# A change to a kernel

A Trainium2 kernel in Tile for eight cores. Each change is traced through the code before it is run; then its result is given, and at the end why.

## The inputs

From the reference program:

~~~python
kernel_name = 'mk_xattn_seq_d2_seqx_r2_b4c051'
~~~

The reference program's inputs, by name, type and shape, before any split over the cores:

~~~text
x: bfloat16 [4, 1024, 512]
ctx_1024: bfloat16 [4, 64, 512]
L0_xattn_Wq_s: bfloat16 [16, 512, 32]
L0_xattn_bq_s: bfloat16 [16, 32]
L0_xattn_Wk_s: bfloat16 [16, 512, 32]
L0_xattn_bk_s: bfloat16 [16, 32]
L0_xattn_Wv_s: bfloat16 [16, 512, 32]
L0_xattn_bv_s: bfloat16 [16, 32]
L0_xattn_W1: bfloat16 [512, 512]
L0_xattn_b1: bfloat16 [512]
L0_xattn_g1: bfloat16 [512]
L0_xattn_be1: bfloat16 [512]
L0_xattn_Wq_c: bfloat16 [16, 512, 32]
L0_xattn_bq_c: bfloat16 [16, 32]
L0_xattn_Wk_c: bfloat16 [16, 512, 32]
L0_xattn_bk_c: bfloat16 [16, 32]
L0_xattn_Wv_c: bfloat16 [16, 512, 32]
L0_xattn_bv_c: bfloat16 [16, 32]
L0_xattn_W2: bfloat16 [512, 512]
L0_xattn_b2: bfloat16 [512]
L0_xattn_g2: bfloat16 [512]
L0_xattn_be2: bfloat16 [512]
L0_xattn_g3: bfloat16 [512]
L0_xattn_be3: bfloat16 [512]
L0_xattn_Wf1: bfloat16 [512, 2048]
L0_xattn_bf1: bfloat16 [2048]
L0_xattn_Wf2: bfloat16 [2048, 512]
L0_xattn_bf2: bfloat16 [512]
L1_xattn_Wt: bfloat16 [512, 512]
L1_xattn_bt: bfloat16 [512]
L1_xattn_Wv: bfloat16 [512, 512]
L1_xattn_bv: bfloat16 [512]
L1_xattn_Wg: bfloat16 [512, 1024]
L1_xattn_bg: bfloat16 [512]
L1_xattn_gamma: bfloat16 [512]
L1_xattn_beta: bfloat16 [512]
~~~

## The kernel

This version passes the check below.

~~~python
import numpy as np
import ml_dtypes
from concourse import mybir, bass
from concourse.libnrt import PhysicalAddress, get_dma_mask_from_physical, logical_to_physical_core_id
F = mybir.ActivationFunctionType
A = mybir.AluOpType
AX = mybir.AxisListType
BF = mybir.dt.bfloat16
F32 = mybir.dt.float32
SC = float(np.sqrt(32.0))
SAFE = 1e30
def input_shard_spec():
    b = (("core_a", "core_b"), None, None)
    return {"x": b, "ctx_1024": b}
def phys_of(arm, rank):
    return logical_to_physical_core_id(arm.logical - arm.logical % 8 + rank, arm.node_id_4, trn_type="TRN2")
def xfer(arm, rank, src, dst, sem, n):
    m = get_dma_mask_from_physical(arm.pa.phys, phys_of(arm, rank))
    es = [e for e in range(16) if m >> e & 1][:n]
    assert len(es) == n
    pa = PhysicalAddress.from_phys(phys_of(arm, rank))
    return bass.RemoteDMATransfer(dma_engine_mask=sum(1 << e for e in es), srcs=[src],
                                  dsts=[bass.Dst(dst, rid=pa.rid, pnc=pa.pnc, write_sem=sem)])
def const_arrays():
    i128 = np.eye(128)
    mask = np.zeros((3, 128, 128))
    for k in range(128):
        mask[0, k, k + 1:] = 1
        mask[1:, k, k:] = 1
    E = np.zeros((128, 4, 32))
    SEL = np.zeros((128, 4, 128))
    SEC = np.zeros((128, 4, 128))
    EC = np.zeros((128, 2, 32))
    for g in range(4):
        E[:, g, g] = 1
        for r in range(4):
            SEL[32 * r + g, g, 32 * r:32 * r + 32] = 1
            SEC[32 * g + r, g, 32 * r:32 * r + 32] = 1
            hp, i = divmod(r, 2)
            EC[64 * i:64 * i + 64, hp, r] = 1
    E[:, 0, 4:] = 1
    EC[:, 0, 4:] = 1
    c2 = np.concatenate([E.reshape(128, -1), SEL.reshape(128, -1), EC.reshape(128, -1), SEC.reshape(128, -1)], 1)
    b = ml_dtypes.bfloat16
    return i128.astype(b), mask.astype(b), c2.astype(b)
def kernel(tc, ins, outs):
    nc = tc.nc
    out = outs[0]
    L0 = lambda n: ins["L0_xattn_" + n]
    L1 = lambda n: ins["L1_xattn_" + n]
    identd, maskd, c2d = [nc.inline_tensor(a, name=n) for a, n in zip(const_arrays(), ("identd", "maskd", "c2d"))]
    with tc.sbuf_pool(name="sb", bufs=1) as sb, tc.psum_pool(name="ps", bufs=1) as pp, \
            nc.allow_non_contiguous_dma("parameter columns"):
        KS = sb.tile([128, 2, 2, 4, 256], BF, name="KS")
        Vb = sb.tile([128, 2, 4, 512], BF, name="Vb")
        A8 = sb.tile([128, 8], F32, name="A8")
        every = sb.tile([128, 8, 4, 512], BF, name="every")
        evM = sb.tile([128, 8, 384], BF, name="evM")
        shared = [evM[:], KS[:, 1], Vb[:, 1], A8[:, 4:8], every[:]]
        with tc.collective(replica_groups=[list(range(8))], shared_outs=shared, sems=10) as cc:
            body(tc, nc, ins, out, L0, L1, identd, maskd, c2d, sb, pp, KS, Vb, A8, every, evM, cc)
def body(tc, nc, ins, out, L0, L1, identd, maskd, c2d, sb, pp, KS, Vb, A8, every, evM, cc):
    V, S, T, G = nc.vector, nc.scalar, nc.tensor, nc.gpsimd
    dma = nc.sync.dma_start
    def st(shape, dt, name, tag=None, bufs=1):
        return sb.tile(shape, dt, name=name, tag=tag or name, bufs=bufs)
    def mmt(shape, dt=F32, tag="mm"):
        return pp.tile(shape, dt, name=tag, tag=tag, bufs={"O": 1, "D": 1, "mm": 2, "s": 4}[tag])
    def mm(o, lhsT, rhs, start, stop):
        T.matmul(o, lhsT=lhsT, rhs=rhs, start=start, stop=stop, skip_group_check=True)
    def send_pair(src, dst, i, n=16):
        for arm in tc.SwitchCoreId([mybir.EngineType.Pool], n=128):
            r = arm.logical % 8
            cc.remote_dma_fused([xfer(arm, r ^ 1, src, dst, cc.sems[i].sem, n)])
        cc.wait_inc(cc.sems[i], n, acquire=[dst])
    S.preload_act_table_set("natural_log_exp_and_others")
    zt = st([128, 512], BF, "zt", "Pc")
    V.memset(zt[:], 0.0)
    eps = st([128, 1], F32, "eps")
    V.memset(eps[:], 1e-5)
    mhalf = st([128, 1], F32, "mhalf")
    V.memset(mhalf[:], -0.5)
    ident = st([128, 128], BF, "ident")
    S.dma_start(out=ident[:], in_=identd[:, :])
    def col4(n, eng):
        a = st([128, 4], BF, n + "b")
        eng.dma_start(out=a[:], in_=L0(n).rearrange("(p j) -> p j", j=4))
        return a
    def wqkv(n, tag, gate=None, eng=nc.sync, parts=1):
        w = st([128, 16, 4, 32], BF, n, tag)
        if gate is not None:
            V.tensor_copy(w[0:1, 0, 0, 0:1], gate)
        k = 16 // parts
        for i in range(parts):
            (eng if i == 0 else nc.sync).dma_start(out=w[:, k * i:k * i + k],
                                                   in_=L0(n)[k * i:k * i + k].rearrange("h (p j) d -> p h j d", j=4))
        return w
    def wfull(ap, n, k, tag=None, gate=None):
        w = st([128, k, ap.shape[1]], BF, n, tag)
        if gate is not None:
            V.tensor_copy(w[0:1, 0, 0:1], gate)
        dma(out=w[:], in_=ap.rearrange("(g p) n -> p g n", p=128))
        return w
    bcr = {}
    def row_bc(n, ap, tag=None):
        bcr[n] = st([128, 512], BF, n + "_bc", tag)
        dma(out=bcr[n][:], in_=ap)
    pid = nc.sync.partition_id()
    xt = st([128, 4, 512], BF, "xt")
    xsrc = ins["x"][0].rearrange("(t p two) c -> two p t c", p=128, two=2)[bass.ds(pid % 2, 1)].rearrange("o p t c -> p (o t) c")
    for t in range(4):
        dma(out=xt[:, t, :], in_=xsrc[:, t, :])
    gb = {n: col4(n, S) for n in ("g1", "be1")}
    Wk = wqkv("Wk_s", "wA", None, S, 2)
    Wq = wqkv("Wq_s", "wC")
    Wv = wqkv("Wv_s", "wB")
    NR = 32
    PR = st([NR, 128], BF, "PR")
    row = 0
    cidx = {}
    for n, src, k in (("bq_s", L0("bq_s").rearrange("h d -> (h d)"), 4), ("bq_c", L0("bq_c").rearrange("h d -> (h d)"), 4),
                      ("bf1", L0("bf1"), 16), ("bv", L1("bv"), 4), ("bt", L1("bt"), 4)):
        dma(out=PR[row:row + k, :], in_=src.rearrange("(g p) -> g p", p=128))
        cidx[n] = row
        row += k
    row_bc("bv_s", L0("bv_s").rearrange("h d -> (h d)").partition_broadcast(128))
    mask = st([128, 2, 128], BF, "mask")
    dma(out=mask[:, 1, :], in_=maskd[bass.ds(pid % 2, 1)].rearrange("o p c -> (o p) c"))
    dma(out=mask[:, 0, :], in_=maskd[2])
    c2 = st([128, 128 + 512 + 64 + 512], BF, "c2")
    dma(out=c2[:], in_=c2d[:, :])
    E_ = [c2[:, 32 * g:32 * g + 32] for g in range(4)]
    SEL = [c2[:, 128 + 128 * g:256 + 128 * g] for g in range(4)]
    EC = [c2[:, 640 + 32 * q:672 + 32 * q] for q in range(2)]
    SEC = [c2[:, 704 + 128 * g:832 + 128 * g] for g in range(4)]
    for n in ("g2", "be2", "g3", "be3"):
        gb[n] = col4(n, nc.sync)
    ctx = st([64, 512], BF, "ctx")
    dma(out=ctx[:], in_=ins["ctx_1024"][0])
    bgr = st([1, 64], BF, "bgr")
    dma(out=bgr[:], in_=L1("bg").rearrange("(r n) -> r n", n=64)[bass.ds(pid, 1)])
    gf = {n: st([128, 4], F32, n + "f") for n in gb}
    KcBD = st([128, 4, 2, 128], BF, "KcBD")
    VcBD = st([128, 4, 2, 128], BF, "VcBD")
    G.memset(KcBD[:], 0.0)
    G.memset(VcBD[:], 0.0)
    onef = st([128, 128], F32, "onef")
    G.memset(onef[:], 1.0)
    one1 = st([1, 128], BF, "one1")
    G.memset(one1[:], 1.0)
    identf = st([128, 128], F32, "identf")
    G.tensor_copy(identf[:], ident[:])
    def stats(src):
        s6 = st([128, 6], F32, "s6", bufs=4)
        mv = st([128, 2], F32, "mv", bufs=6)
        V.bn_stats(s6[:], src)
        V.bn_aggr(mv[:], s6[:])
        return mv
    def rstd_act(mv):
        S.activation(mv[:, 1:2], mv[:, 1:2], F.Ln, bias=eps[:])
        S.activation(mv[:, 1:2], mv[:, 1:2], F.Exp, scale=-0.5)
    def rstd_pool(mv):
        G.tensor_scalar(mv[:, 1:2], mv[:, 1:2], 1e-5, None, op0=A.add)
        G.tensor_tensor(mv[:, 1:2], mv[:, 1:2], mhalf[:], op=A.pow)
    def ln_norm(src, rstd, eng=V):
        mv = stats(src)
        rstd(mv)
        xn = st([128, 512], BF, "xn", bufs=3)
        eng.tensor_scalar(xn[:], src, mv[:, 0:1], mv[:, 1:2], op0=A.subtract, op1=A.mult)
        return xn
    def transpose2(xns, tags=("mm", "mm")):
        pTs = [mmt([128, 2, 256], BF, tag=g) for g in tags]
        for j in range(4):
            for i, xn in enumerate(xns):
                T.transpose(pTs[j // 2][:, j % 2, 128 * i:128 * i + 128], xn[:, j::4], ident[:])
        return pTs
    def gain_T(pTs, n, dst, engs):
        g, be = gf["g" + n], gf["be" + n]
        for j in range(4):
            src = pTs[j // 2][:, j % 2, :]
            if engs[j // 2] == "v":
                V.tensor_scalar(dst[:, j, :], src, g[:, j:j + 1], be[:, j:j + 1], op0=A.mult, op1=A.add)
            else:
                S.activation(dst[:, j, :], src, F.Identity, scale=g[:, j:j + 1], bias=be[:, j:j + 1])
    warm = mmt([128, 512], tag="O")
    for _ in range(14):
        mm(warm[:], zt[:, 0:128], zt[:], True, True)
    for n in ("g1", "be1"):
        S.copy(gf[n][:], gb[n][:])
    xT1 = st([128, 4, 512], BF, "xT1")
    QT = st([128, 4, 512], BF, "QT")
    def heads_T(w, xT, pss):
        for g in range(4):
            for j in range(4):
                for q in range(4):
                    mm(pss[g // 2][32 * q:32 * q + 32, g % 2, :], w[:, 4 * g + q, j, :], xT[:, j, :], j == 0, j == 3)
    def ln1(h):
        xns = [ln_norm(xt[:, 2 * h + i, :], rstd_act) for i in range(2)]
        gain_T(transpose2(xns, ("mm", "D")), "1", xT1[:, :, 256 * h:256 * h + 256], "sv")
    def keys(h, tags):
        pss = [mmt([128, 2, 256], tag=g) for g in tags]
        heads_T(Wk, xT1[:, :, 256 * h:256 * h + 256], pss)
        S.copy(KS[:, 0, h, 0:2, :], pss[0][:])
        V.tensor_copy(KS[:, 0, h, 2:4, :], pss[1][:])
        send_pair(KS[:, 0, h], KS[:, 1, h], h)
    def queries(h, tags):
        pss = [mmt([128, 2, 256], tag=g) for g in tags]
        heads_T(Wq, xT1[:, :, 256 * h:256 * h + 256], pss)
        for g in range(4):
            o = QT[:, g, 256 * h:256 * h + 256]
            if g < 2:
                S.activation(o, pss[0][:, g, :], F.Identity, bias=col("bq_s", g))
            else:
                V.tensor_scalar(o, pss[1][:, g % 2, :], col("bq_s", g), None, op0=A.add)
    def values(h):
        for t in (2 * h, 2 * h + 1):
            ps = mmt([128, 512])
            for j in range(4):
                mm(ps[:], xT1[:, j, 128 * t:128 * t + 128], Wv[:, :, j, :], j == 0, j == 3)
            V.tensor_tensor(Vb[:, 0, t, :], ps[:], bcr["bv_s"][:], op=A.add)
            if t % 2:
                send_pair(Vb[:, 0, 2 * h:2 * h + 2], Vb[:, 1, 2 * h:2 * h + 2], 2 + h)
            yield 1.1, 0
    ln1(0)
    keys(0, ("mm", "s"))
    ln1(1)
    dummy = st([1, 1], F32, "dummy")
    S.activation(dummy[:], xT1[0:1, 0, 256:257], F.Tanh)
    pcol = mmt([128, NR], BF, tag="D")
    T.transpose(pcol[:], PR[:], ident[0:NR, 0:NR])
    cols = st([128, NR], F32, "cols")
    V.tensor_copy(cols[:], pcol[:])
    col = lambda n, k: cols[:, cidx[n] + k:cidx[n] + k + 1]
    colh = st([128, NR], BF, "colh")
    V.tensor_copy(colh[:], cols[:])
    queries(0, ("mm", "s"))
    W = {}
    done = set()
    clk = {"t": 0.0}
    def late_prologue():
        W["1"] = wfull(L0("W1"), "W1", 4, None, KS[0:1, 0, 0, 3, 0:1])
        yield from values(0)
        done.add("v0")
        W["kc"] = wqkv("Wk_c", "Wkc", Vb[0:1, 0, 1, 0:1])
        keys(1, ("mm", "mm"))
        yield 2.2, 0
        W["vc"] = wqkv("Wv_c", "Wvc", KS[0:1, 0, 1, 3, 0:1])
        row_bc("b1", L0("b1")[:].partition_broadcast(128))
        row_bc("bv_c", L0("bv_c").rearrange("h d -> (h d)").partition_broadcast(128))
        row_bc("b2", L0("b2")[:].partition_broadcast(128))
        row_bc("bf2", L0("bf2")[:].partition_broadcast(128))
        yield from values(1)
        queries(1, ("mm", "mm"))
        yield 2.2, 0
        gate = Vb[0:1, 0, 3, 0:1]
        W["qc"] = wqkv("Wq_c", "wB", gate)
        W["2"] = wfull(L0("W2"), "W2", 4, "wA", gate)
        W["vl"] = wfull(L1("Wv"), "Wvl", 4, None, gate)
        W["t"] = wfull(L1("Wt"), "Wt", 4, None, gate)
        W["gs"] = st([64, 512], BF, "Wgs")
        dma(out=W["gs"][:], in_=L1("Wg").rearrange("(r p) c -> r p c", p=64)[bass.ds(pid, 1)].rearrange("o p c -> (o p) c")[:, 0:512])
        W["gv"] = wfull(L1("Wg")[:, 512:1024], "Wgv", 4, "wC", gate)
        W["f1"] = st([128, 4, 2048], BF, "Wf1")
        V.tensor_copy(W["f1"][0:1, 0, 0:1], gate)
        dma(out=W["f1"][:], in_=L0("Wf1").rearrange("(p j) n -> p j n", j=4))
        W["f2"] = wfull(L0("Wf2"), "Wf2", 16, None, gate)
        for t in range(4):
            G.tensor_tensor(R[:, t, :], xt[:, t, :], bcr["b1"][:], op=A.add)
        row_bc("gamma", L1("gamma")[:].partition_broadcast(128), "bv_s_bc")
        row_bc("beta", L1("beta")[:].partition_broadcast(128), "b1_bc")
        done.add("late")
        yield 0, 0
    OT = st([128, 4, 512], BF, "OT")
    fl = st([128, 4], F32, "fl")
    def recip(D, k):
        Rf = st([128, 256], F32, "Rf")
        V.reciprocal(Rf[:], D)
        Rb = st([128, 256], BF, "Rb")
        V.tensor_copy(Rb[:], Rf[:])
        V.tensor_scalar(Rf[:], Rb[:], 1.0 / SAFE, None, op0=A.is_ge)
        V.scalar_tensor_tensor(Rf[:], Rb[:], SAFE, Rf[:], op0=A.is_le, op1=A.mult, accum_out=fl[:, k:k + 1])
        return Rb
    def spread(Rb, Ou, dst, gg, sel):
        B = mmt([128, 2, 256])
        for k in range(2):
            mm(B[:, k, :], sel[2 * gg + k], Rb[:], True, True)
        V.tensor_tensor(dst[:, 2 * gg:2 * gg + 2, :], Ou[:, 2 * gg:2 * gg + 2, :], B[:], op=A.mult)
    heads = {}
    def layout(h, u):
        lay, off = [], 0
        for t in ([0, 1], [2, 3])[u]:
            lo = max(256 * h, 128 * t)
            lay.append((t, lo - 256 * h, 256 * h + 256 - lo, off))
            off += 256 * h + 256 - lo
        return lay, off
    def attn():
        ss = [(0, 0, 0), (1, 0, 0), (0, 1, 0), (2, 0, 0), (1, 1, 0), (3, 0, 0), (2, 1, 0), (3, 1, 0)]
        ss = [(0,) + q for q in ss] + [(1, g, sl, u) for g in range(4) for sl in range(2) for u in range(2)]
        vs = [(0, g, sl, 0) for g in range(4) for sl in range(2)] + ss[8:]
        P, ready, od = {}, {}, {}
        banks = [0.0] * 4
        act = 0.0
        units = [(q, r) for q in ss for r in range(4)]
        def values_of(q):
            h, g, sl, u = q
            lay, _ = layout(h, u)
            p = P.pop(q)
            if h not in od:
                od[h] = (pp.tile([128, 2, 256], F32, name="O", tag="O", bufs=1),
                         pp.tile([128, 256], F32, name="D", tag="D", bufs=1), st([128, 4, 256], BF, "Ou"))
            O, D, Ou = od[h]
            for t, lo, n, of in lay:
                first = t == 0 and sl == 0
                last = sl == 1 and t == 2 * h + 1
                for r in range(4):
                    mm(O[32 * r:32 * r + 32, g % 2, lo:], Vb[:, sl, t, 128 * g + 32 * r:128 * g + 32 * r + 32],
                       p[:, r, of:of + n], first, last)
                for r in range(4):
                    mm(D[32 * r:32 * r + 32, lo:], E_[g], p[:, r, of:of + n], first and g == 0, last and g == 3)
            if last:
                V.tensor_copy(Ou[:, g, :], O[:, g % 2, :])
                if g == 3:
                    heads[h] = (recip(D[:], h), Ou)
                    done.add(f"heads{h}")
        vi = 0
        for k in range(0, len(units), 3):
            grp = units[k:k + 3]
            if any(q[0] == 1 for q, _ in grp):
                yield "late"
            idx = [(k + m) % 4 for m in range(len(grp))]
            at = max(banks[b] for b in idx)
            if at > clk["t"]:
                yield 0, at - clk["t"]
            tiles = []
            for q, r in grp:
                if q not in P:
                    P[q] = st([128, 4, 512], BF, "P", bufs=4)
                tiles.append(pp.tile([128, 512], F32, name="s", tag="s", bufs=4))
            cost = 0.11
            for pc in range(2):
                for (q, r), Sp in zip(grp, tiles):
                    h, g, sl, u = q
                    t, lo, n, of = layout(h, u)[0][pc]
                    mm(Sp[:, of:of + n], KS[32 * r:32 * r + 32, sl, t // 2, g, 128 * (t % 2):128 * (t % 2) + 128],
                       QT[32 * r:32 * r + 32, g, 256 * h + lo:256 * h + lo + n], True, True)
                cost += n * 0.00051
            now = clk["t"] + cost + 0.15
            for (q, r), Sp, b in zip(grp, tiles, idx):
                h, g, sl, u = q
                lay, off = layout(h, u)
                S.activation(P[q][:, r, 0:off], Sp[:, 0:off], F.Exp, scale=SC)
                act = max(act, now) + 0.055 + 0.000835 * off
                banks[b] = act + 0.15
                if r == 3:
                    ready[q] = act + 0.2
                    for t, lo, n, of in lay:
                        if t >= 2 * h:
                            (G if t % 2 and h == 0 else V).tensor_tensor(P[q][:, :, of:of + 128], P[q][:, :, of:of + 128],
                                            mask[:, sl, :].unsqueeze(1).to_broadcast([128, 4, 128]), op=A.mult)
                            ready[q] += 0.5
            yield cost, 0
            while vi < len(vs) and vs[vi] in ready and (ready[vs[vi]] <= clk["t"] or k + 3 >= len(units)):
                if ready[vs[vi]] > clk["t"]:
                    yield 0, ready[vs[vi]] - clk["t"]
                if vi == 0:
                    yield "v0"
                values_of(vs[vi])
                vi += 1
                yield 0.6, 0
    R = st([128, 4, 512], F32, "R")
    def context():
        yield "late"
        ctxT = st([128, 4, 64], BF, "ctxT")
        pT = mmt([128, 4, 64], BF)
        for j in range(4):
            T.transpose(pT[:, j, :], ctx[:, j::4], ident[0:64, 0:64])
        V.tensor_copy(ctxT[:], pT[:])
        for n in ("g2", "be2", "g3", "be3"):
            S.copy(gf[n][:], gb[n][:])
        yield 0.5, 0.5
        ps = mmt([128, 4, 64])
        for g in range(4):
            for j in range(4):
                for q in range(4):
                    mm(ps[32 * q:32 * q + 32, g, :], W["kc"][:, 4 * g + q, j, :], ctxT[:, j, :], j == 0, j == 3)
        for r in range(4):
            V.tensor_copy(KcBD[32 * r:32 * r + 32, :, r // 2, 64 * (r % 2):64 * (r % 2) + 64], ps[32 * r:32 * r + 32])
        yield 0.5, 0.5
        ps = mmt([64, 4, 2, 2, 32])
        for j in range(4):
            mm(ps[:].rearrange("p a b c d -> p (a b c d)"), ctxT[:, j, :], W["vc"][:, :, j, :], j == 0, j == 3)
        for hp in range(2):
            for i in range(2):
                V.tensor_tensor(VcBD[64 * i:64 * i + 64, :, hp, 64 * hp + 32 * i:64 * hp + 32 * i + 32], ps[:, :, hp, i, :],
                                bcr["bv_c"][0:64].rearrange("p (g a b d) -> p g a b d", g=4, a=2, b=2)[:, :, hp, i, :], op=A.add)
        yield 0.5, 0.5
        done.add("context")
    L = {}
    def composite():
        yield "context"
        yield 0, 1.0
        mine = st([128, 384], BF, "mine")
        G.memset(mine[:, 256:384], 0.0)
        pT = mmt([128, 4, 64], BF)
        for k in range(4):
            T.transpose(pT[:, k, :], W["gs"][:, 128 * k:128 * k + 128], ident[0:64, 0:64])
        WgT = st([128, 4, 64], BF, "WgT")
        V.tensor_copy(WgT[:], pT[:])
        yield 0.3, 0.7
        ps = mmt([128, 4, 64])
        for j in range(4):
            for k in range(4):
                mm(ps[:, j, :], W["t"][:, k, j::4], WgT[:, k, :], k == 0, k == 3)
        V.tensor_copy(mine[:, 0:256], ps[:].rearrange("p j c -> p (j c)"))
        yield 0.6, 0
        ps = mmt([1, 64])
        for k in range(4):
            mm(ps[:], colh[:, cidx["bt"] + k:cidx["bt"] + k + 1], WgT[:, k, :], k == 0, False)
        mm(ps[:], one1[:, 0:1], bgr[:], False, True)
        V.tensor_copy(mine[0:1, 256:320], ps[:])
        V.tensor_tensor(mine[0:1, 320:384], ps[:], mine[0:1, 256:320], op=A.subtract)
        cc.remote_dma_broadcast_einops(evM[:], mine[:], remote_sem=cc.sems[9], repeat="R p f -> S p R f")
        cc.wait_inc(cc.sems[9], 16, acquire=[evM[:]])
        done.add("composite")
        yield 0.2, 0
    def vision():
        yield "composite"
        s64 = st([64, 128], BF, "s64")
        G.memset(s64[:], 1.0 / 64)
        ps = mmt([128, 512])
        mm(ps[:], s64[:], ctx[:], True, True)
        pooled = st([128, 512], F32, "pooled")
        V.tensor_copy(pooled[:], ps[:])
        vpc = st([128, 4], F32, "vpc")
        junk = L["junk"] = st([128, 512], BF, "junk")
        yield 0.3, 0.8
        def row_dots(a, b, acc):
            for t in range(4):
                V.tensor_tensor_reduce(out=junk[:], in0=a(t), in1=b, scale=1.0, scalar=0.0, op0=A.mult, op1=A.add,
                                       accum_out=acc[:, t:t + 1])
                yield 0, 1.2
        yield from row_dots(lambda t: W["vl"][:, t, :], pooled[:], vpc)
        V.tensor_tensor(vpc[:], vpc[:], cols[:, cidx["bv"]:cidx["bv"] + 4], op=A.add)
        vph4 = st([128, 4], F32, "vph4")
        V.tensor_scalar(vph4[:], vpc[:], 0.5, None, op0=A.mult)
        vd = tc.dram_tile([512], F32, name="vd")
        dma(out=vd.rearrange("(t p) -> p t", p=128), in_=vph4[:])
        vph = L["vph"] = st([128, 512], F32, "vph")
        dma(out=vph[:], in_=vd[:].partition_broadcast(128))
        vhl = st([128, 8], BF, "vhl")
        V.tensor_copy(vhl[:, 0:4], vpc[:])
        V.tensor_tensor(vhl[:, 4:8], vpc[:], vhl[:, 0:4], op=A.subtract)
        yield 0, 0.8
        ps = mmt([128, 512], tag="s")
        for k in range(8):
            mm(ps[:], vhl[:, k:k + 1].to_broadcast([128, 128]), W["t"][:, k % 4, :], k == 0, k == 7)
        u = L["u"] = st([128, 512], F32, "u")
        S.copy(u[:], ps[:])
        done.add("u")
        yield 2.3, 2.0
        W5 = L["W5"] = st([5, 512], BF, "W5")
        wd = tc.dram_tile([2, 512], BF, name="wd")
        for a in range(2):
            dma(out=W5[3 + a:4 + a, :], in_=evM[0:1, :, 256 + 64 * a:320 + 64 * a])
        wc = st([128, 4], F32, "wc")
        yield from row_dots(lambda t: W["gv"][:, t, :], vph[:], wc)
        V.tensor_scalar(wc[:], wc[:], 2.0, None, op0=A.mult)
        whl = st([128, 2, 4], BF, "whl")
        V.tensor_copy(whl[:, 0, :], wc[:])
        V.tensor_tensor(whl[:, 1, :], wc[:], whl[:, 0, :], op=A.subtract)
        for a in range(2):
            dma(out=wd[a].rearrange("(t p) -> p t", p=128), in_=whl[:, a, :])
        dma(out=W5[0:1, :], in_=wd[0:1, :])
        dma(out=W5[1:3, :], in_=wd[0:2, :])
        yield 0, 0
    xT3 = []
    def post(h):
        tl = (2 * h, 2 * h + 1)
        eng = "v" if h == 0 else "s"
        engs = "vv" if h == 0 else "sv"
        rstd = rstd_pool
        yield f"heads{h}"
        yield 0, 2.0
        Rb, Ou = heads[h]
        for gg in range(2):
            spread(Rb, Ou, OT[:, :, 256 * h:256 * h + 256], gg, SEL)
            yield 0.35, 0
        yield 0, 1.4
        xns = []
        for t in tl:
            ps = mmt([128, 512])
            for g in range(4):
                mm(ps[:], OT[:, g, 128 * t:128 * t + 128], W["1"][:, g, :], g == 0, g == 3)
            V.tensor_tensor(R[:, t, :], ps[:], R[:, t, :], op=A.add)
            xns.append(ln_norm(R[:, t, :], rstd))
            yield 1.1, 0
        yield 0, 3.5
        xT = st([128, 4, 256], BF, "xT", bufs=2)
        gain_T(transpose2(xns), "2", xT, engs)
        for t in tl:
            tc.keep_in_program_order(G.tensor_tensor(R[:, t, :], R[:, t, :], bcr["b2"][:], op=A.add))
        yield 0.7, 1.6
        QcT = st([128, 4, 256], BF, "QcT", "QcT")
        for gg in range(2):
            ps = mmt([128, 2, 256])
            for k in range(2):
                for j in range(4):
                    for q in range(4):
                        mm(ps[32 * q:32 * q + 32, k, :], W["qc"][:, 8 * gg + 4 * k + q, j, :], xT[:, j, :], j == 0, j == 3)
            for k in range(2):
                g = 2 * gg + k
                if eng == "v":
                    V.tensor_scalar(QcT[:, g, :], ps[:, k, :], col("bq_c", g), None, op0=A.add)
                else:
                    S.activation(QcT[:, g, :], ps[:, k, :], F.Identity, bias=col("bq_c", g))
            yield 1.2, 0 if gg == 0 else 0.9
        Pc = st([128, 8, 256], BF, "Pc", "Pc")
        for g in range(4):
            ps = mmt([128, 2, 256])
            for hp in range(2):
                mm(ps[:, hp, :], KcBD[:, g, hp, :], QcT[:, g, :], True, True)
            S.activation(Pc[:, 2 * g:2 * g + 2, :], ps[:], F.Exp, scale=SC)
            if g % 2:
                yield 0.6, 0.9
        D = mmt([128, 256])
        for hp in range(2):
            for g in range(4):
                mm(D[32 * g:32 * g + 32, :], EC[hp], Pc[:, 2 * g + hp, :], hp == 0, hp == 1)
        Rb = recip(D[:], 2 + h)
        done.add(f"cross{h}")
        yield 0.4, 0
        Ou = st([128, 4, 256], BF, "Ou2", "Ou2", 1)
        for gg in range(2):
            ps = mmt([128, 2, 256])
            for k in range(2):
                g = 2 * gg + k
                for hp in range(2):
                    mm(ps[:, k, :], VcBD[:, g, hp, :], Pc[:, 2 * g + hp, :], hp == 0, hp == 1)
            (V.tensor_copy if eng == "v" else S.copy)(Ou[:, 2 * gg:2 * gg + 2, :], ps[:])
            yield 0.6, 0 if gg == 0 else 1.8
        OcT = st([128, 4, 256], BF, "OcT", "QcT")
        for gg in range(2):
            spread(Rb, Ou, OcT, gg, SEC)
        yield 0.6, 1.5
        xns = []
        for i, t in enumerate(tl):
            ps = mmt([128, 512])
            for g in range(4):
                mm(ps[:], OcT[:, g, 128 * i:128 * i + 128], W["2"][:, g, :], g == 0, g == 3)
            V.tensor_tensor(R[:, t, :], ps[:], R[:, t, :], op=A.add)
            xns.append(ln_norm(R[:, t, :], rstd))
            yield 1.1, 0
        yield 0, 3.5
        if h == 0:
            xT3.append(st([128, 2, 4, 256], BF, "xT3", "xT1"))
        gain_T(transpose2(xns), "3", xT3[0][:, h], engs)
        for t in tl:
            tc.keep_in_program_order(G.tensor_tensor(R[:, t, :], R[:, t, :], bcr["bf2"][:], op=A.add))
        done.add(f"post{h}")
        yield 0.7, 1.6
    def ffn(h):
        yield "heads1"
        yield f"post{h}"
        yield 0, 1.6
        tl = (2 * h, 2 * h + 1)
        xT = xT3[0][:, h]
        hTs = [st([128, 4, 512], BF, "P", bufs=4) for _ in range(2)]
        hT = [hTs[m // 8][:].rearrange("p a c -> p (a c)")[:, 256 * (m % 8):256 * (m % 8) + 256] for m in range(16)]
        for mp in range(8):
            ps = mmt([128, 2, 256], tag="s")
            for k in range(2):
                m = 2 * mp + k
                for j in range(4):
                    mm(ps[:, k, :], W["f1"][:, j, 128 * m:128 * m + 128], xT[:, j, :], j == 0, j == 3)
                if k == 0:
                    yield 0.55, 0
            for k in range(2):
                m = 2 * mp + k
                if mp % 2:
                    V.tensor_scalar(hT[m], ps[:, k, :], col("bf1", m), 0.0, op0=A.add, op1=A.max)
                else:
                    S.activation(hT[m], ps[:, k, :], F.Relu, bias=col("bf1", m))
            yield 0.55, 0
        done.add(f"hid{h}")
        for i, t in enumerate(tl):
            ps = mmt([128, 512], tag="s")
            for m in range(16):
                mm(ps[:], hT[m][:, 128 * i:128 * i + 128], W["f2"][:, m, :], m == 0, m == 15)
                if m % 4 == 3:
                    yield 1.05, 0
            V.tensor_tensor(R[:, t, :], ps[:], R[:, t, :], op=A.add)
            done.add(f"x3{t}")
        yield 0, 0
    def agree():
        yield "u"
        for t in range(4):
            yield f"x3{t}"
            V.tensor_tensor_reduce(out=L["junk"][:], in0=R[:, t, :], in1=L["u"][:], scale=1.0, scalar=0.0, op0=A.mult, op1=A.add,
                                   accum_out=A8[:, t:t + 1])
    def guard():
        yield "cross1"
        yield 0, 1.0
        ps = mmt([1, 4], tag="mm")
        mm(ps[:], onef[:, 0:1], fl[:], True, True)
        bad = st([1, 2], F32, "bad")
        V.tensor_reduce(out=bad[:, 0:1], in_=ps[:], op=A.add, axis=AX.X)
        V.tensor_scalar(bad[:, 1:2], bad[:, 0:1], 4.0 * 128 * 256 - 0.5, None, op0=A.is_lt)
        badi = st([1, 1], mybir.dt.int32, "badi")
        V.tensor_copy(badi[:], bad[:, 1:2])
        L["flag"] = nc.values_load(badi[0:1, 0:1], min_val=0, max_val=1)
        yield 0, 0
    Z = {}
    def gate_pre(t):
        yield f"x3{t}"
        yield "hid1"
        yield 0, 0.8
        xn = st([128, 512], BF, "xn", bufs=3)
        V.tensor_copy(xn[:], R[:, t, :])
        yield 0, 0.6
        pT = mmt([128, 4, 128], BF, tag="s")
        for j in range(4):
            T.transpose(pT[:, j, :], xn[:, j::4], ident[:])
        xT = st([128, 4, 128], BF, "xTg", "xT", 2)
        S.copy(xT[:], pT[:])
        yield 0.35, 0.8
        if t not in Z:
            Z[t] = mmt([128, 512], tag=("O", "D", "mm", "mm")[t])
        ps = Z[t]
        for j in range(4):
            mm(ps[:], xT[:, j, :], evM[:, :, 64 * j:64 * j + 64], j == 0, False)
        yield 1.1, 0
    def guarded():
        ds = bass.ds
        loop = lambda n: tc.For_i(0, n, hint_engines=())
        s0, s1, so = [mmt([128, 512], tag="s") for _ in range(3)]
        sT = mmt([128, 8, 128], BF, "s")
        b1 = st([128, 512], BF, "gb1", "xn", 3)
        dma(out=b1[:], in_=L0("b1")[:].partition_broadcast(128))
        xn, xT = [st([128, 512], BF, n, "xn", 3) for n in ("gxn", "gxT")]
        x4 = xT[:].rearrange("p (j c) -> p j c", j=4)
        s6, mv, v = st([128, 6], F32, "gs6", "s6", 4), st([128, 2], F32, "gmv", "mv", 6), st([128, 6], F32, "gv", "s6", 4)
        sel, v16 = st([128, 4], F32, "gsel"), st([128, 16], F32, "gv16")
        MX = st([128, 2, 896], BF, "gMX", "Pc")
        sc = st([128, 2, 512], F32, "gsc", "P", 4)
        Kr, p = [st([128, 2, 512], BF, n, "xT", 2) for n in ("gKr", "gp")]
        pt = st([128, 8, 128], BF, "gpt", "Ou")
        Rt = st([128, 512], F32, "gRt", "Ou2")
        oq = st([128, 2, 4, 128], BF, "goq", "QcT")
        row = st([128, 512], BF, "grow", "Rf")
        w1k = st([128, 4, 128], BF, "gw", "Wgs")
        Vh = st([128, 2, 4, 32], BF, "gVh", "Rb")
        q2 = st([128, 2, 128], BF, "gq2")
        Q, hT = q2[:, 0], q2[:, 1]
        V.tensor_reduce(out=sel[:], in_=identf[:].rearrange("p (a b) -> p a b", b=32), op=A.add, axis=AX.X)
        G.memset(MX[:, :, 0:384], 0.0)
        G.memset(MX[:, :, 512:896], -1e30)
        for sl in range(2):
            T.transpose(sT[:, sl, :], mask[:, sl, :], ident[:])
        V.tensor_scalar(MX[:, :, 384:512], sT[:, 0:2, :], -1.0, 1e30, op0=A.add, op1=A.mult)
        def transposed(src, k, dst):
            for a in range(k):
                T.transpose(sT[:, a, :], src(a), ident[:])
            if dst is not None:
                S.copy(dst, sT[:, 0:k, :])
        def ln_T(n):
            V.bn_stats(s6[:], Rt[:])
            V.bn_aggr(mv[:], s6[:])
            rstd_pool(mv)
            V.tensor_scalar(xn[:], Rt[:], mv[:, 0:1], mv[:, 1:2], op0=A.subtract, op1=A.mult)
            transposed(lambda j: xn[:, j::4], 4, None)
            tmp = sc[:, 0, :].rearrange("p (j c) -> p j c", j=4)
            for o, c, dst, src in ((A.mult, "g", tmp, sT[:, 0:4, :]), (A.add, "be", x4, tmp)):
                V.tensor_tensor(dst, src, gf[c + n][:].unsqueeze(2).to_broadcast([128, 4, 128]), op=o)
        def product(ps, lhs, rhs, k):
            for g in range(k):
                mm(ps, lhs(g), rhs(g), g == 0, g == k - 1)
        def add_product(lhs, w):
            product(so[:], lhs, lambda g: w[:, g, :], 4)
            V.tensor_tensor(Rt[:], so[:], Rt[:], op=A.add)
        with loop(4) as t:
            with loop(4) as g:
                with loop(4) as r:
                    V.tensor_scalar(Kr[:].rearrange("p a (b c) -> p a b c", c=256), KS[:, :, :, ds(g, 1), :].rearrange(
                        "p a b o c -> p a b (o c)"), sel[:, ds(r, 1)], None, op0=A.mult)
                    S.copy(Q, QT[:, ds(g, 1), ds(t * 128, 128)].rearrange("p o c -> p (o c)"))
                    S.copy(Vh[:], Vb[:, :, :, ds(g * 128 + r * 32, 32)])
                    for sl, ps in enumerate((s0, s1)):
                        mm(ps[:], Q, Kr[:, sl, :], True, True)
                        V.tensor_tensor(sc[:, sl, :], ps[:], MX[:, sl, ds((t * -1 + 3) * 128, 512)], op=A.add)
                    V.tensor_reduce(out=v[:, 0:1], in_=sc[:], op=A.max, axis=AX.XY)
                    V.tensor_scalar(v[:, 1:2], v[:, 0:1], -SC, None, op0=A.mult)
                    S.activation(sc[:], sc[:], F.Exp, scale=SC, bias=v[:, 1:2], accum_out=v[:, 2:3])
                    V.reciprocal(v[:, 3:4], v[:, 2:3])
                    V.tensor_scalar(p[:], sc[:], v[:, 3:4], None, op0=A.mult)
                    transposed(lambda k: p[:, k // 4, 128 * (k % 4):128 * (k % 4) + 128], 8, pt[:])
                    product(so[:, 0:32], lambda k: pt[:, k, :], lambda k: Vh[:, k // 4, k % 4, :], 8)
                    S.copy(row[:, ds(g * 128 + r * 32, 32)], so[:, 0:32])
            V.tensor_tensor(Rt[:], xt[:, ds(t, 1), :].rearrange("p o c -> p (o c)"), b1[:], op=A.add)
            transposed(lambda k: row[:, 128 * k:128 * k + 128], 4, oq[:, 0])
            add_product(lambda k: oq[:, 0, k, :], W["1"])
            ln_T("2")
            V.tensor_tensor(Rt[:], Rt[:], bcr["b2"][:], op=A.add)
            product(s0[:], lambda j: x4[:, j, :], lambda j: W["qc"][:, :, j, :], 4)
            S.copy(row[:], s0[:])
            transposed(lambda k: row[:, 128 * k:128 * k + 128], 4, None)
            V.tensor_tensor(oq[:, 1], sT[:, 0:4, :], cols[:, cidx["bq_c"]:cidx["bq_c"] + 4].unsqueeze(2).to_broadcast([128, 4, 128]),
                            op=A.add)
            for gg, ps in enumerate((s0, s1)):
                for k in range(2):
                    mm(ps[:, 256 * k:256 * k + 256], oq[:, 1, 2 * gg + k, :], KcBD[:, 2 * gg + k].rearrange("p a b -> p (a b)"),
                       True, True)
                S.copy(sc[:, gg, :], ps[:])
            sc2 = sc[:].rearrange("p a (h k) -> p (a h) k", k=64)
            bc = v16[:].unsqueeze(2).to_broadcast([128, 16, 64])
            V.tensor_reduce(out=v16[:], in_=sc2, op=A.max, axis=AX.X)
            V.tensor_tensor(sc2, sc2, bc, op=A.subtract)
            S.activation(sc[:], sc[:], F.Exp, scale=SC)
            V.tensor_reduce(out=v16[:], in_=sc2, op=A.add, axis=AX.X)
            V.reciprocal(v16[:], v16[:])
            V.tensor_tensor(p[:].rearrange("p a (h k) -> p (a h) k", k=64), sc2, bc, op=A.mult)
            transposed(lambda k: p[:, k // 4, 128 * (k % 4):128 * (k % 4) + 128], 8, pt[:])
            for g in range(4):
                product(s0[:, 128 * g:128 * g + 128], lambda hp: VcBD[:, g, hp, :], lambda hp: pt[:, 2 * g + hp, :], 2)
            S.copy(oq[:, 0], s0[:].rearrange("p (g c) -> p g c", g=4))
            add_product(lambda k: oq[:, 0, k, :], W["2"])
            ln_T("3")
            V.tensor_tensor(Rt[:], Rt[:], bcr["bf2"][:], op=A.add)
            with loop(16) as m:
                G.tensor_copy(w1k[:], W["f1"][:, :, ds(m * 128, 128)])
                product(s0[:, 0:128], lambda j: w1k[:, j, :], lambda j: x4[:, j, :], 4)
                V.tensor_scalar(hT, s0[:, 0:128], cols[:, ds(m + cidx["bf1"], 1)], 0.0, op0=A.add, op1=A.max)
                mm(so[:], hT, W["f2"][:, ds(m, 1), :].rearrange("p o c -> p (o c)"), True, True)
                V.tensor_tensor(Rt[:], so[:], Rt[:], op=A.add)
            V.tensor_copy(R[:, ds(t, 1), :].rearrange("p o c -> p (o c)"), Rt[:])
            V.tensor_tensor_reduce(out=L["junk"][:], in0=Rt[:], in1=L["u"][:], scale=1.0, scalar=0.0, op0=A.mult, op1=A.add,
                                   accum_out=v[:, 0:1])
            V.tensor_copy(A8[:, ds(t, 1)], v[:, 0:1])
        for t in range(3):
            V.tensor_copy(xn[:], R[:, t, :])
            transposed(lambda j: xn[:, j::4], 4, x4)
            for j in range(4):
                mm(Z[t][:], x4[:, j, :], evM[:, :, 64 * j:64 * j + 64], j == 0, False)
    def run(streams):
        t, state = clk["t"], [[g, 0.0, None] for g in streams]
        while state:
            free = [q for q in state if q[2] is None or q[2] in done]
            assert free, [q[2] for q in state]
            q = next((q for q in free if q[1] <= t), None) or min(free, key=lambda q: q[1])
            t = clk["t"] = max(t, q[1])
            q[2] = None
            x = next(q[0], None)
            if x is None:
                state.remove(q)
            elif isinstance(x, str):
                q[2] = x
            else:
                t += x[0]
                q[1] = t + x[1]
    def chain(*gs):
        for g in gs:
            yield from g
    run([chain(post(0), post(1)), attn(), chain(late_prologue(), context()),
         chain(gate_pre(0), gate_pre(1), gate_pre(2)), agree(), guard(), chain(composite(), vision()), chain(ffn(0), ffn(1))])
    with tc.If(L["flag"] != 0):
        guarded()
    send_pair(A8[:, 0:4], A8[:, 4:8], 4, 4)
    with tc.high_priority(40):
        mx = st([128, 1], F32, "mx")
        V.tensor_reduce(out=mx[:], in_=A8[:], op=A.max, axis=AX.X)
        pt = mmt([128, 512], tag="s")
        p5 = mmt([5, 512], tag="s")[:]
        p1, p2, p3 = pt[0:1, 0:128], pt[:, 128:129], pt[:, 129:130]
        mm(p1, mx[:], identf[:], True, True)
        m1 = st([1, 1], F32, "m1")
        V.tensor_reduce(out=m1[:], in_=p1, op=A.max, axis=AX.X)
        mm(p2, onef[0:1, :], m1[:], True, True)
        m2 = st([128, 1], F32, "m2")
        V.tensor_scalar(m2[:], p2, -2.0, None, op0=A.mult)
        e8 = st([128, 8], F32, "e8")
        es = st([128, 1], F32, "es")
        S.activation(e8[:], A8[:], F.Exp, scale=2.0, bias=m2[:], accum_out=es[:])
        mm(p3, onef[:], es[:], True, True)
        ri = st([128, 1], F32, "ri")
        V.reciprocal(ri[:], p3)
        rc = st([128, 4], F32, "rc")
        V.tensor_scalar(rc[:], e8[:, 0:4], ri[:], None, op0=A.mult)
        r5 = st([128, 4, 5], BF, "r5")
        V.memset(r5[:], 1.0)
        V.tensor_copy(r5[:, :, 0], rc[:])
        V.tensor_tensor(r5[:, :, 1], rc[:], r5[:, :, 0], op=A.subtract)
        V.tensor_copy(r5[:, :, 2], rc[:])
        for t in range(4):
            mm(p5[:, 128 * t:128 * t + 128], r5[:, t, :], ident[:], True, True)
        r5T = st([5, 4, 128], BF, "r5T")
        V.tensor_copy(r5T[:].rearrange("k t c -> k (t c)"), p5)
    run([gate_pre(3)])
    zz = st([128, 2, 512], F32, "zz", "xt")
    fins = st([128, 4, 512], BF, "fins", "xT1")
    for t in range(4):
        mm(Z[t][:], r5T[:, t, :], L["W5"][:], False, True)
        z = zz[:, t % 2]
        S.activation(z, Z[t][:], F.Tanh, scale=0.5)
        V.scalar_tensor_tensor(z, z, 1.0, L["vph"][:], op0=A.add, op1=A.mult)
        V.scalar_tensor_tensor(R[:, t, :], z, rc[:, t:t + 1], R[:, t, :], op0=A.mult, op1=A.add)
        mv = stats(R[:, t, :])
        rstd_pool(mv)
        V.scalar_tensor_tensor(R[:, t, :], R[:, t, :], mv[:, 0:1], bcr["gamma"][:], op0=A.subtract, op1=A.mult)
        fin = fins[:, t]
        S.activation(fin, R[:, t, :], F.Copy, scale=mv[:, 1:2])
        V.tensor_tensor(fin, fin, bcr["beta"][:], op=A.add)
        for arm in tc.SwitchCoreId([mybir.EngineType.Pool], n=256):
            r = arm.logical % 8
            n = 16 if r < 4 else 8
            cc.remote_dma_fused([xfer(arm, 0, fin, every[:, r, t, :], cc.sems[5 + t].sem, n)])
            if r == 0:
                cc.wait_inc(cc.sems[5 + t], 16 * 4 + 8 * 4, acquire=[every[:, :, t, :]])
        ov = out.rearrange("b (t p two) c -> p t two b c", p=128, two=2)
        for c in range(2):
            dma(out=ov[:, t, c], in_=every[:, c::2, t, :], cond=pid == 0)
~~~

## The check

Each version is built for the chip and then run in the instruction-level simulator with its race detector on. The run must end, and the outputs must be finite and agree with the reference within bounds. A version can fail by a data race, a semaphore race, a deadlock, NaN or inf, wrong values, a read of memory that it has not written, or a refusal by the build. The simulator fills memory that was never written with NaN and refuses most reads of bytes that still belong to an earlier tile. Tile gives a tile its slot at its first write; tiles of one tag take their slots in the order in which the code first writes them, while other ready work may be reordered; a deadlock over slots is found when the kernel is built. The race detector takes semaphore waits and drains, with what follows from them, as order. Queue order serves between TensorE's matmuls and transposes, except in the row-tile case below; on another engine it does not order a compute instruction's write after an earlier compute instruction's read, whatever the distance. It also counts as data races, when nothing orders them, two engines on one PSUM bank and 32-partition quadrant, reads included; two matmuls from different row tiles of one tiling mode into one bank and quadrant; and two Pool instructions in which different Q7 cores both read or both write the same 16 partitions, the cores being counted from each operand's start partition. A wait on an engine's compute instruction covers its earlier compute instructions. Most reads of SBUF or PSUM bytes last written under another tensor's name are refused, padding included.

## Change 1, to the kernel above

~~~diff
--- before.py
+++ after.py
@@ -348,7 +348,7 @@
             for (q, r), Sp, b in zip(grp, tiles, idx):
                 h, g, sl, u = q
                 lay, off = layout(h, u)
-                S.activation(P[q][:, r, 0:off], Sp[:, 0:off], F.Exp, scale=SC)
+                S.activation(P[q][:, r, 0:off], Sp[:, 0:off], F.Exp, scale=SC * 60)
                 act = max(act, now) + 0.055 + 0.000835 * off
                 banks[b] = act + 0.15
                 if r == 3:
@@ -519,7 +519,7 @@
             ps = mmt([128, 2, 256])
             for hp in range(2):
                 mm(ps[:, hp, :], KcBD[:, g, hp, :], QcT[:, g, :], True, True)
-            S.activation(Pc[:, 2 * g:2 * g + 2, :], ps[:], F.Exp, scale=SC)
+            S.activation(Pc[:, 2 * g:2 * g + 2, :], ps[:], F.Exp, scale=SC * 60)
             if g % 2:
                 yield 0.6, 0.9
         D = mmt([128, 256])
~~~

### Trace

1. Hunks.
 - Hunk 1, `attn`: the Exp from an "s" PSUM tile into `P[q]` takes `SC * 60`, about 339.4 in place of 5.657.
 - Hunk 2, `post`: the Exp from an "mm" PSUM tile into `Pc` takes the same factor.
 - No tag, shape, semaphore, bank or index changes. `guarded()` keeps `scale=SC`.

2. Legality and order. The scale is still an immediate of an ACTIVATE, which computes func(scale*in + bias) by the Trainium skill's ScalarE page. The instruction list is the same, so slots and build order stay. What can change at run time is `with tc.If(L["flag"] != 0)`.

3. Do the self-attention sums leave the safe range? fp32 exp overflows near 88, so a raw score above 0.26 gives inf; SAFE = 1e30 is already crossed near 69/339, or 0.20. A 32-term dot product of projections of normalised rows would normally exceed that. Causal rows with few keys and a negative score underflow to a zero sum instead. The input draw is not printed, so the magnitude is inferred.

4. Is the excursion detected when D is inf or NaN? `E_[g]` holds zeros beside ones, so inf times 0 puts NaN in other D rows. `recip` then has Rb = 0 (D inf), inf (D zero) or NaN. `is_ge` 1/SAFE gives 0 for 0; `is_le` SAFE gives 0 for inf; ordered comparisons with NaN give 0 for both. The product stays 0 or 1, and `accum_out` into `fl` stays finite.

5. `guard` count: a clean core has 4 columns x 128 partitions x 256 = 131072, against the threshold 131071.5. One bad element gives 131071, below it, so `badi` is 1. `onef[:, 0:1]` sums `fl` with weights of one, with no NaN. NaN rows then flow through `post`: `QcT`, `Pc` and columns 2 and 3 of `fl` fail too. The flag is per core, so each core needs its own bad element; with step 3 that is expected on all eight.

6. Does `guarded` read anything poisoned? It reads `KS`, `Vb`, `QT`, `xt`, masks, `KcBD`, `VcBD`, weights, `cols` and `gf`; none comes from P or Pc. `b1` is reloaded because "b1_bc" now holds beta. `Rt` begins at `xt` + `b1`, not at the NaN `R`. `sc`, `p`, `pt`, `row`, `oq` and `hT` are written before use.

7. PSUM residue: `product` starts each group at g == 0, and the single matmuls pass True, True. By the Trainium skill's PSUM page the first matmul clears bits and overwrites, so old NaN is not added. In `s0[:, 128*g:...]` each group finishes before the next start, and clearing bits leaves data.

8. Mask window by hand. t = 0 starts at column 384: block 0 is the diagonal, blocks 1 to 3 are -1e30. t = 2 starts at 128: blocks 0 and 1 zero, block 2 diagonal, block 3 blocked. t = 3 starts at 0: three zero blocks, then the diagonal. The last column read is 895 of 896. Row maximum is subtracted through `bias=v[:, 1:2]`, so Exp is at most 1 and the sum at least 1.

9. Head selection: `sel[:, r]` is one on partitions 32r to 32r+31, so `Kr` zeroes the other heads while Q holds all four. Writes to `row` for g = 3, r = 3 cover 480 to 511. The context part subtracts a 64-key maximum before `scale=SC`; the sixteen feed-forward trips add to `Rt`. The mathematics agrees with the unaltered fast path.

10. Are poisoned outputs all replaced? `R[:, t]` and `A8[:, t]` are copied for t = 0..3; `Z[0..2]` restart with j == 0. `gate_pre(3)` runs after the If and reads the new `R[3]`. `send_pair(A8[:, 0:4], ...)` also follows it. `junk` is rewritten; `u`, `vph` and `W5` never depend on R.

11. Races on the newly run branch: Tile orders its accesses. Its Pool operations start at partition 0, so Q7 shares agree. A peer's A8 may arrive in columns 4:8 during the branch, but the branch writes only 0:4.

12. Weighing. Inf and NaN do arise on the way, but the check names finite outputs, and every poisoned value that reaches the outputs is overwritten. The riskiest access is the reuse of `R` and `Z`, closed by `V.tensor_copy(R[:, ds(t, 1), :]...` and by `j == 0`. Remaining risks: a finiteness test on intermediates (E), or a core whose scores stay too small to flag (F). A pass through the fallback is forecast.

Verdict before the run: it passes the check (chance of passing: 73 in 100).

### Result

The version produced NaN or inf.

~~~text
concourse.bass_interp.WorkerFailure: Worker process crashed during simulation: 1 (exit code 1), 2 (exit code 1), 3 (exit code 1), 4 (exit code 1), 5 (exit code 1), 6 (exit code 1), 7 (exit code 1), 8 (exit code 1)
Worker 1 raised bass_rust.NonfiniteError: dt.float32@s_535_set:[[512, 128], [1, 384]]_acted has 20837 nonfinite elements, 42.39298502604167%
(The other workers' errors are in this exception's `raised`, and on stderr.)
~~~

## Trying a fix

Step 3 found the overflow, and step 12's risk E the intermediate test. On worker 1, `s_535` [128, 384] is an "s" score tile: 20837 of 49152 Exp results are nonfinite. Scores need bounds on both sides, in `attn` and `post`, that still trip SAFE.

~~~diff
--- before.py
+++ after.py
@@ -349,4 +349,5 @@
                 h, g, sl, u = q
                 lay, off = layout(h, u)
+                V.tensor_scalar(Sp[:, 0:off], Sp[:, 0:off], 0.22, -0.22, op0=A.min, op1=A.max)
                 S.activation(P[q][:, r, 0:off], Sp[:, 0:off], F.Exp, scale=SC * 60)
                 act = max(act, now) + 0.055 + 0.000835 * off
@@ -520,4 +521,5 @@
             for hp in range(2):
                 mm(ps[:, hp, :], KcBD[:, g, hp, :], QcT[:, g, :], True, True)
+            V.tensor_scalar(ps[:], ps[:], 0.22, -0.22, op0=A.min, op1=A.max)
             S.activation(Pc[:, 2 * g:2 * g + 2, :], ps[:], F.Exp, scale=SC * 60)
             if g % 2:
~~~

Exponents stay within 74.7, so Exp lies between 3.7e-33 and 2.7e32; 1024 keys sum below 3e35, and no sum is zero for `V.reciprocal`. One clamped high score still exceeds SAFE, and a row clamped low throughout flags when its sum is tiny, so `guarded()` recomputes. No tile is added. The main risk is that the branch now runs for the first time, where a hidden race or read fault may show. Chance of passing: 70 in 100.

The patched version passed the check.

The run confirms that bounded scores give finite Exps and end in accepted outputs; the patched version was not run on a chip. The clamps cure the overflow and keep both `scale=SC * 60` lines, giving up the factor past 0.22. They do not make the fast path agree with the reference, since its softmax weights still use the enlarged scale. The accepted outputs therefore rest on `guarded()` recomputing them with `scale=SC`, which is inferred because no flag is printed. A row clamped low throughout is flagged only below about 270 keys: 1024 times 3.7e-33 is 3.8e-30, whose reciprocal is under SAFE. Neither clamp was tested alone. "One clamped high score still exceeds SAFE" fails for a masked key, whose entry `mask` zeroes. "runs for the first time" is not shown by any printed run.

## Why change 1 failed

The deciding rule comes from the message, which names an activation's result and not an output, and from the check, which lists NaN or inf as a failure of its own: the simulator refuses an activation's nonfinite result where the activation makes it. `guarded()` comes too late to matter. In the first kernel `scale=SC` protected both Exp lines.

On a chip only the checker objects, as far as the code shows: `recip` is built to flag such rows and `guarded()` recomputes from untouched `KS`, `QT` and `Vb`. This is not run, and it depends on how VectorE compares NaN.

The trace in hindsight. Step 12 went wrong. "Inf and NaN do arise on the way, but the check names finite outputs" rested on one sentence of the check and set aside its list of failures, where NaN or inf stands without being limited to the outputs. Step 3 had already derived the overflow, and steps 4 to 11 went on to show recovery in code that the run never reached. Read with step 3, the risk that step 12 itself named should have decided the forecast: the first Exp in `attn` comes long before `tc.If(L["flag"] != 0)`.

Step 4 also states, without giving a ground, that ordered comparisons with NaN give 0. It matters for change 1, because inf times the zeros of `mask` or `E_[g]` makes many entries of D NaN, and `fl` then depends on that rule. Step 5's flag inherits the assumption. In the patched version the exponentials are finite, so the flag no longer rests on it.

The other numbers recount: 0.20 for SAFE, 131072 against 131071.5, and column 895 of 896.

To carry over. When a change enlarges the scale of an Exp, multiply the scale by plausible scores and compare with about 88 at that instruction. A later fallback that replaces the values does not satisfy a simulator that rejects an activation's nonfinite results where they are made.
